# Gated cross-attention block with a quantised feed-forward layer, chunk by chunk

A Trainium2 kernel in raw Bass, and a series of changes to it. Each change is traced through the code, then its result is given.

The kernel walks the batch in `CH` chunks of four pairs, and `pace` gives each engine the same sequence of steps: a peeled head, a `Fori` loop over two chunks per pass, and a peeled tail. In one step the engines work on several chunks at once: `now` in attention, `nxt` in the row maxima, `new` in normalisation and projection, and `old` in the second half of the feed-forward layer. The sync engine loads, spreads the bf16 parts of q and k into rows, and stores; the tensor engine does matmuls and transposes into PSUM; the scalar engine does `Exp`, `Gelu` and copies; Pool splits and rounds; the vector engine does statistics, maxima, scaling and residuals. All order between engines comes from counting semaphores: `after` waits for a count per chunk, and `after_turn` for a count per use of one of two slots. The on-chip buffers that a chunk's DMAs write, and `y_t`, have two slots, chosen by the parity of the chunk.

## The inputs

The reference program's inputs, by name, type and shape:

~~~text
x: float32 [128, 64, 128]
ctx_1024: float32 [128, 64, 128]
mask_Bx1x1xS2_if1: int32 [128, 1, 1, 64]
g_xattn: float32 [1]
g_ffn: float32 [1]
L0_xattn_w_q: float32 [128, 128]
L0_xattn_b_q: float32 [128]
L0_xattn_w_k: float32 [128, 128]
L0_xattn_b_k: float32 [128]
L0_xattn_w_v: float32 [128, 128]
L0_xattn_b_v: float32 [128]
L0_xattn_w_o: float32 [128, 128]
L0_xattn_b_o: float32 [128]
L0_ffn_w1: float32 [512, 128]
L0_ffn_b1: float32 [512]
L0_ffn_w2: float32 [128, 512]
L0_ffn_b2: float32 [128]
~~~

## The kernel

This version passes the check below. Parts that the changes do not touch are left out, as marked.

~~~python
from contextlib import ExitStack
import numpy as np
import concourse.bass as bass
from concourse import mybir
F32 = mybir.dt.float32
BF16 = mybir.dt.bfloat16
I32 = mybir.dt.int32
ALU = mybir.AluOpType
ACT = mybir.ActivationFunctionType
AX = mybir.AxisListType
P = 128
H = 16
HP = H // 2
DK = 8
PAIRS = 4
TOK = PAIRS * P
HALF = TOK // 2
S = 64
HID = 512
SLOT = 64
TERMS = ((0, 0), (0, 1), (1, 0), (1, 1), (0, 2), (2, 0))
MASK_ROW = DK * len(TERMS)
MAX_ROW = MASK_ROW + 3
VW = 2 * 2 * DK + 2
VN = 96
VROW = (HP - 1) * VW + VN
NEG = 1e9
ROUND = 1.5 * 2.0 ** 23
EPS = 1e-5
SPREAD_DMAS = 4 * len(TERMS) + 4
MAX_DMAS = 12
def bf16_parts(value, n=3):
    parts = []
    for _ in range(n):
        bits = np.float32(value).view(np.uint32)
        bits = np.uint32((int(bits) + 0x7FFF + ((int(bits) >> 16) & 1)) & 0xFFFF0000)
        part = float(bits.view(np.float32))
        parts.append(part)
        value -= part
    assert value == 0
    return parts
class Chunk:
    def __init__(self, k, off):
        self.k, self.off = k, off
    def plus(self, n):
        return Chunk(self.k, self.off + n)
    def count(self, per, n):
        return self.k * (2 * per) + (self.off * per + n)
    def turn_count(self, per):
        return self.k * per + (self.off // 2 + 1) * per
    @property
    def slot(self):
        return self.off % 2
    def exists(self, chunks):
        return not isinstance(self.k, int) or 0 <= self.off < chunks
def flamingo_kernel(nc, x, ctx, mask, g_xattn, g_ffn, wq, bq, wk, bk, wv, bv, wo, bo, w1, b1, w2, b2, out):
    B, _, D = x.shape
    CH = B // (2 * PAIRS)
    assert D == P and CH % 2 == 0 and CH >= 8
    x_v = x.rearrange("(c j b) s d -> c (b s) j d", j=PAIRS, b=2)
    ctx_v = ctx.rearrange("(c j b) s d -> c (b s) j d", j=PAIRS, b=2)
    out_v = out.rearrange("(c j b) s d -> c (b s) j d", j=PAIRS, b=2)
    mask_v = mask.rearrange("b x y s -> (x y b s)")
    neg_parts = bf16_parts(NEG)
    with ExitStack() as stack:
        def sb(name, shape, dt=F32):
            return stack.enter_context(nc.sbuf_tensor(name, shape, dt))
        def psum(name, shape, dt=F32):
            return stack.enter_context(nc.psum_tensor(name, shape, dt))
        def sem(name):
            return stack.enter_context(nc.semaphore(name))
        ident = sb("ident", [P, P])
        ident_b = sb("ident_b", [P, P], BF16)
        ones_f = sb("ones_f", [P, P])
        minus_half = sb("minus_half", [P, PAIRS])
        w_raw = sb("w_raw", [P, 4, P])
# ... lines 77 to 97 left out
        mask_neg = sb("mask_neg", [P, 3, S], BF16)
        mask_heads = sb("mask_heads", [3 * H, 2, CH * HALF], BF16)
        zero_rows = sb("zero_rows", [3, H * HALF], BF16)
        one_rows = sb("one_rows", [3, H * HALF], BF16)
# ... lines 102 to 157 left out
        x_in = [sem(f"x_in{i}") for i in range(2)]
        ctx_in = [sem(f"ctx_in{i}") for i in range(2)]
        mask_in = [sem(f"mask_in{i}") for i in range(2)]
        spread_in = [sem(f"spread_in{i}") for i in range(2)]
        max_in = [sem(f"max_in{i}") for i in range(2)]
        y_stored = [sem(f"y_stored{i}") for i in range(2)]
        ident_0 = sem("ident_0")
        ident_set = sem("ident_set")
        tiles_0 = sem("tiles_0")
        setup_v = sem("setup_v")
        setup_w = sem("setup_w")
        weight_sum = sem("weight_sum")
        w4_T = sem("w4_T")
        w1_T = sem("w1_T")
        w2_T = sem("w2_T")
        weights_ready = sem("weights_ready")
        gates_ready = sem("gates_ready")
        passed = sem("passed")
        keep_ready = sem("keep_ready")
        ln1_stats = sem("ln1_stats")
        ln1_mean = sem("ln1_mean")
        ln1_var = sem("ln1_var")
        ln1_rstd = sem("ln1_rstd")
        xn_ready = sem("xn_ready")
        x_T = sem("x_T")
        xnT_ready = sem("xnT_ready")
        ctx_T = sem("ctx_T")
        ctxT_ready = sem("ctxT_ready")
        q_done = sem("q_done")
        q_ready = sem("q_ready")
        k_done = sem("k_done")
        k_ready = sem("k_ready")
        v_done = sem("v_done")
        v_ready = sem("v_ready")
        split = sem("split")
# ... lines 193 to 208 left out
        x1_ready = sem("x1_ready")
        ln2_step = sem("ln2_step")
        ln2_var = sem("ln2_var")
        ln2_g = sem("ln2_g")
# ... lines 213 to 220 left out
        up_ready = sem("up_ready")
        hid_ready = sem("hid_ready")
        hsum_ready = sem("hsum_ready")
        hs_step = sem("hs_step")
        hs_var = sem("hs_var")
        hs_g = sem("hs_g")
        hs_ready = sem("hs_ready")
        hq_f_ready = sem("hq_f_ready")
        hq_ready = sem("hq_ready")
        hq_T = sem("hq_T")
        hqT_ready = sem("hqT_ready")
        y_done = sem("y_done")
        y_ready = sem("y_ready")
        LN2_STEPS = 2 * PAIRS + 7
        HS_STEPS = PAIRS + 3
        SETUP_DMAS = 15
        def pace(eng, step):
            for i in range(-2, 3):
                step(Chunk(0, i))
            with eng.Fori(0, (CH - 6) // 2) as k:
                for off in (3, 4):
                    step(Chunk(k, off))
            for i in range(CH - 3, CH + 1):
                step(Chunk(0, i))
        def after(eng, semaphore, chunk, per, n):
            value = chunk.count(per, n)
            assert isinstance(value, int) or chunk.off * per + n > 0
            if not isinstance(value, int) or value > 0:
                eng.wait_ge(semaphore, value)
        def after_turn(eng, semaphores, chunk, per):
            value = chunk.turn_count(per)
            assert isinstance(value, int) or chunk.off >= 0
            if not isinstance(value, int) or value > 0:
                eng.wait_ge(semaphores[chunk.slot], value)
        def bare(eng):
            eng.sem_inc(passed, 1)
        block = stack.enter_context(nc.Block())
        @block.sync
        def _(sp):
            def of_chunk(view, c):
                if isinstance(c.k, int):
                    return view[c.off]
                return view[bass.ds(c.k * 2 + c.off, 1)].rearrange("a p j d -> p (a j) d")
            def load(c):
                after(sp, xn_ready, c.plus(-2), PAIRS, PAIRS)
                after(sp, xbo_ready, c.plus(-2), 1, 1)
                sp.dma_start(x_t[c.slot][:, :, :], of_chunk(x_v, c)).then_inc(x_in[c.slot], 16)
                after(sp, ctx_T, c.plus(-2), 1, 1)
                sp.dma_start(ctx_t[c.slot][:, :, :], of_chunk(ctx_v, c)).then_inc(ctx_in[c.slot], 16)
                after(sp, keep_ready, c.plus(-2), 1, 1)
                at = c.off * TOK if isinstance(c.k, int) else c.k * (2 * TOK) + c.off * TOK
                sp.dma_start(mask_t[c.slot][:, :],
                             mask_v[bass.ds(at, TOK)].partition_broadcast(P)).then_inc(mask_in[c.slot], 16)
            def set_rows(c):
                after(sp, t_done, c.plus(-2), 2 * PAIRS, 2 * PAIRS)
                done = spread_in[c.slot]
                at = c.off * HALF if isinstance(c.k, int) else c.k * (2 * HALF) + c.off * HALF
                for b in range(2):
                    row = SLOT * b + MAX_ROW
                    sp.dma_start(q_s[c.slot][row:row + 3, :, :], zero_rows[:, :]).then_inc(done, 16)
                    row = SLOT * b + MASK_ROW
                    sp.dma_start(k_s[c.slot][row:row + 3, :, :, b, :],
                                 mask_heads[:, b, bass.ds(at, HALF)]).then_inc(done, 16)
            def spread(c):
                done = spread_in[c.slot]
                for semaphore, parts, which in ((q_split, q_p, 0), (k_split, k_p, 1)):
                    after(sp, semaphore, c, 1, 1)
                    for n, term in enumerate(TERMS):
                        for b in range(2):
                            row = SLOT * b + DK * n
                            to = (k_s[c.slot][row:row + DK, :, :, b, :] if which
                                  else q_s[c.slot][row:row + DK, :, :])
                            sp.dma_start(to, parts[:, term[which], b * HALF:(b + 1) * HALF]).then_inc(done, 16)
            def maxima(c):
                after(sp, max_ready, c, 1, 1)
                for b in range(2):
                    for n in range(3):
                        row = SLOT * b + MAX_ROW + n
                        for a in range(2):
                            sp.dma_start(q_s[c.slot][row:row + 1, a * HP:(a + 1) * HP, :],
                                         max_p[32 * b:32 * b + 32, n, a * S:(a + 1) * S])\
                              .then_inc(max_in[c.slot], 16)
            def store(c):
                after(sp, y_ready, c, PAIRS, PAIRS)
                sp.dma_start(of_chunk(out_v, c), y_t[c.slot][:, :, :]).then_inc(y_stored[c.slot], 16)
            load(Chunk(0, 0))
# ... lines 307 to 310 left out
            sp.dma_start(w12_raw[:, 1, :], w2).then_inc(weights_in, 16)
            with nc.allow_non_contiguous_dma(reason="128 words, once"):
                sp.dma_start(bq_c[:, :], bq.rearrange("(h d) -> d h", d=DK)).then_inc(weights_in, 16)
                sp.dma_start(bk_c[:, :], bk.rearrange("(h d) -> d h", d=DK)).then_inc(weights_in, 16)
# ... lines 315 to 330 left out
            for n in range(3):
                sp.dma_start(mask_heads[n * H + 1:(n + 1) * H, :, :],
                             mask_heads[n * H:n * H + 1, :, :].rearrange("p b t -> p (b t)").unsqueeze(1)
                             .to_broadcast([1, H - 1, 2 * CH * HALF])).then_inc(rows_set, 16)
            sp.wait_ge(rows_set, 17 * 16)
            def step(i):
                if i.plus(1).exists(CH):
                    maxima(i.plus(1))
                if i.plus(3).exists(CH):
                    load(i.plus(3))
                if i.plus(2).exists(CH):
                    set_rows(i.plus(2))
                    spread(i.plus(2))
                if i.plus(-1).exists(CH):
                    store(i.plus(-1))
            pace(sp, step)
            for i in range(2):
                sp.wait_ge(y_stored[i], 16 * CH // 2)
        @block.tensor
        def _(pe):
            pe.wait_ge(ident_set, 2)
            pe.wait_ge(weights_in, 16 * SETUP_DMAS)
            for n in range(4):
# ... lines 354 to 391 left out
                                                    start=True, stop=True)
                    last.then_inc(t_done, 1)
            def values(c, j):
                if j == 0:
                    after(pe, v_ready, c, 2, 2)
                after(pe, att_ready, c, PAIRS, j)
                for f in range(2):
                    after(pe, exp_done, c, 2 * PAIRS, 2 * j + f + 1)
                    for n in range(HP // 2):
                        hp = f * (HP // 2) + n
                        last = nc.tensor.matmul(o_ps[:, hp * VW:hp * VW + VN], probs[j % 2][:, hp, :, :],
                                                v_s[c.slot][:, j, hp * VW:hp * VW + VN], start=True, stop=True)
                last.then_inc(o_done, 1)
            def hidden_T(c, j):
                after(pe, hq_ready, c, PAIRS, j + 1)
                if j == 0:
                    after(pe, xqT_ready, c.plus(1), 1, 0)
                after(pe, y_ready, c, PAIRS, j)
                for n in range(HID // P):
                    last = nc.tensor.transpose(qT_ps[:, n * P:(n + 1) * P], hq[j % 2][:, n * P:(n + 1) * P],
                                               ident_b[:, :])
                last.then_inc(hq_T, 1)
            def down(c, j):
                after(pe, hqT_ready, c, PAIRS, j + 1)
                for n in range(HID // P):
                    last = nc.tensor.matmul(y_out, hqT[j % 2][:, n, :], w2qT[:, n, :],
                                            start=(n == 0), stop=(n == HID // P - 1))
                last.then_inc(y_done, 1)
            def step(i):
                now, nxt, new, old = i, i.plus(1), i.plus(2), i.plus(-1)
                has = [c.exists(CH) for c in (now, nxt, new, old)]
                now_, nxt_, new_, old_ = has
                if now_:
                    scores(now, 0)
                    scores(now, 1)
                    values(now, 0)
                    scores(now, 2)
                    values(now, 1)
                if nxt_:
                    scores_max(nxt, 0)
                if old_:
                    hidden_T(old, 0)
                if now_:
                    scores(now, 3)
                if old_:
                    down(old, 0)
                if now_:
                    values(now, 2)
                if old_:
                    hidden_T(old, 1)
                if nxt_:
                    scores_max(nxt, 1)
                if old_:
                    down(old, 1)
                if now_:
                    values(now, 3)
                if old_:
                    hidden_T(old, 2)
                if nxt_:
                    scores_max(nxt, 2)
                if old_:
                    down(old, 2)
                if nxt_:
                    scores_max(nxt, 3)
                if old_:
                    hidden_T(old, 3)
                if now_:
                    after(pe, att_ready, now, PAIRS, PAIRS)
# ... lines 460 to 463 left out
                if new_:
# ... lines 465 to 469 left out
                    last.then_inc(x_T, 1)
                if nxt_:
                    after(pe, s_maxed, nxt, 2 * PAIRS, 2 * PAIRS)
                    after(pe, attT_ready, nxt, 1, 0)
                    after(pe, k_ready, nxt, 1, 1)
                    bare(pe)
                    nc.tensor.transpose(a_ps[0:SLOT, 0:P], row_max[:, :, :, :].rearrange("p b n j -> p (b n j)"),
                                        ident[:, :]).then_inc(max_T, 1)
                if now_:
                    after(pe, attT_ready, now, 1, 1)
                    after(pe, max_ready, nxt if nxt_ else now, 1, 1)
                    for j in range(PAIRS):
                        last = nc.tensor.matmul(a_ps[:, j * P:(j + 1) * P], attT[:, j * P:(j + 1) * P], woT[:, :],
                                                start=True, stop=True)
                    last.then_inc(wo_done, 1)
                if new_:
# ... lines 486 to 489 left out
                    last.then_inc(ctx_T, 1)
                if old_:
                    down(old, 3)
                if new_:
                    after(pe, ctxT_ready, new, 1, 1)
                    nc.tensor.matmul(b_ps[:, :], wqT[:, :], xnT[:, :], start=True, stop=True).then_inc(q_done, 1)
                    after(pe, x1_ready, nxt, 1, 0)
                    if not now_ and nxt_:
                        after(pe, max_ready, nxt, 1, 1)
                    nc.tensor.matmul(a_ps[:, :], wkT[:, :], ctxT[:, :], start=True, stop=True).then_inc(k_done, 1)
                    after(pe, q_ready, new, 1, 1)
# ... lines 501 to 504 left out
                if now_:
                    after(pe, xq_ready, now, 1, 1)
                    after(pe, y_ready, now, PAIRS, 0)
                    for j in range(PAIRS):
                        last = nc.tensor.transpose(qT_ps[:, j * P:(j + 1) * P], xq[:, j, :], ident_b[:, :])
# ... lines 510 to 514 left out
                    for j in range(PAIRS):
                        if j == 1 and new_:
                            after(pe, v_ready, new, 2, 2)
                        if j >= 2:
# ... lines 519 to 523 left out
        def _(act):
            act.wait_ge(weights_in, 16 * SETUP_DMAS)
            nc.scalar.activation(tanh_g[:, :], gates[:, :], ACT.Tanh).then_inc(gates_ready, 1)
            act.wait_ge(weights_ready, 7)
            def step(i):
                now, new = i, i.plus(2)
                if now.exists(CH):
                    for j in range(PAIRS):
                        after(act, o_done, now, PAIRS, j - 1)
                        for f in range(2):
                            after(act, t_done, now, 2 * PAIRS, 2 * j + f + 1)
                            nc.scalar.activation(probs[j % 2][:, f * (HP // 2):(f + 1) * (HP // 2), :, :], t_ps[f][:, :, :, :], ACT.Exp)\
                              .then_inc(exp_done, 1)
                    after(act, att_T, now, 1, 1)
                    after(act, wo_done, now, 1, 0)
                    nc.scalar.copy(attT[:, :], a_ps[:, :]).then_inc(attT_ready, 1)
                if new.exists(CH):
                    after(act, x_T, new, 1, 1)
                    after(act, q_done, new, 1, 0)
                    nc.scalar.copy(xnT[:, :], b_ps[:, :]).then_inc(xnT_ready, 1)
                    after(act, ctx_T, new, 1, 1)
                    after(act, v_done, new, 1, 0)
                    nc.scalar.copy(ctxT[:, :], b_ps[:, :]).then_inc(ctxT_ready, 1)
                    after(act, q_done, new, 1, 1)
                    after(act, q_split, new, 1, 0)
                    nc.scalar.activation(q_f[:, :], b_ps[:, :], ACT.Identity, bias=bq_c[:, :],
                                         scale=float(DK) ** -0.5).then_inc(q_ready, 1)
                if now.exists(CH):
                    after(act, hs_ready, now, 1, 0)
                    after(act, hq_f_ready, now, PAIRS, 0)
                    for j in range(PAIRS):
                        after(act, up_ready, now, PAIRS, j + 1)
                        nc.scalar.activation(hid[:, j, :], up[:, j, :], ACT.Gelu).then_inc(hid_ready, 1)
                    for j in range(PAIRS):
                        after(act, hid_ready, now, PAIRS, j + 1)
                        after(act, hsum_ready, now, PAIRS, j)
                        nc.scalar.activation(square[:, :], hid[:, j, :], ACT.Square,
                                             accum_out=hsum[:, j:j + 1]).then_inc(hsum_ready, 1)
            pace(act, step)
        @block.gpsimd
        def _(pool):
            nc.gpsimd.memset(ident[:, :], 0.0).then_inc(ident_0, 1)
            nc.gpsimd.memset(ident_b[:, :], 0.0).then_inc(ident_0, 1)
            pool.wait_ge(ident_0, 2)
            for m in (ident, ident_b):
                nc.gpsimd.affine_select(out=m[:, :], in_=m[:, :], compare_op=ALU.not_equal, fill=1.0, base=0,
                                        pattern=[[-1, P]], channel_multiplier=1).then_inc(ident_set, 1)
            nc.gpsimd.memset(minus_half[:, :], -0.5).then_inc(ident_set, 1)
            nc.gpsimd.memset(zero_rows[:, :], 0.0).then_inc(tiles_0, 1)
            nc.gpsimd.memset(one_rows[:, :], 1.0).then_inc(tiles_0, 1)
            for i in range(2):
                nc.gpsimd.memset(k_s[i][:, :, :, :, :], 0.0).then_inc(tiles_0, 1)
            pool.wait_ge(weights_ready, 9)
            pool.wait_ge(ident_set, 3)
            def inv_root(to, src, ready, c, done):
                after(pool, ready, c, 1, 1)
                nc.gpsimd.tensor_tensor(to, src, minus_half[:, :], ALU.pow).then_inc(done, 1)
            def halves(tile):
                return tile.rearrange("p (j b s) -> p b j s", j=PAIRS, b=2)
            def parts_of(src, parts, ready, c, sent, done):
                def part(n):
                    return parts[:, n, :].rearrange("p (b j s) -> p b j s", j=PAIRS, b=2)
                left = rest[:, :].rearrange("p (b j s) -> p b j s", j=PAIRS, b=2)
                after(pool, ready, c, 1, 1)
                after_turn(pool, spread_in, c.plus(-1), 16 * SPREAD_DMAS)
                bare(pool)
                nc.gpsimd.tensor_scalar(part(0), halves(src[:, :]), 1.0, 0.0, ALU.mult, ALU.add).then_inc(split, 1)
                after(pool, split, c, 6, sent + 1)
                nc.gpsimd.tensor_tensor(left, halves(src[:, :]), part(0), ALU.subtract).then_inc(split, 1)
                after(pool, split, c, 6, sent + 2)
                bare(pool)
                nc.gpsimd.tensor_scalar(part(1), left, 1.0, 0.0, ALU.mult, ALU.add).then_inc(split, 1)
                after(pool, split, c, 6, sent + 3)
                nc.gpsimd.tensor_tensor(part(2), left, part(1), ALU.subtract).then_inc(done, 1)
            def step(i):
                now, new, old = i, i.plus(2), i.plus(-1)
                if old.exists(CH):
                    inv_root(hs[:, 2, :], hs[:, 1, :], hs_var, old, hs_g)
                if new.exists(CH):
                    inv_root(rstd1[:, :], var1[:, :], ln1_var, new, ln1_rstd)
                if old.exists(CH):
                    after(pool, hs_ready, old, 1, 1)
                    for j in range(PAIRS):
                        after(pool, hq_ready, old, PAIRS, max(j - 1, 0))
                        bare(pool)
                        nc.gpsimd.tensor_scalar(hq_f[j % 2][:, :], hid[:, j, :], hs[:, 5, j:j + 1], ROUND,
                                                ALU.mult, ALU.add).then_inc(hq_f_ready, 1)
                        after(pool, hq_f_ready, old, PAIRS, j + 1)
                        after(pool, hq_T, old, PAIRS, max(j - 1, 0))
                        bare(pool)
                        nc.gpsimd.tensor_scalar(hq[j % 2][:, :], hq_f[j % 2][:, :], 1.0, -ROUND,
                                                ALU.mult, ALU.add).then_inc(hq_ready, 1)
                if new.exists(CH):
                    parts_of(q_f, q_p, q_ready, new, 0, q_split)
                if now.exists(CH):
                    inv_root(ln2[:, 3, :], ln2[:, 2, :], ln2_var, now, ln2_g)
                    after(pool, ln2_ready, now, 1, 1)
                    after(pool, centred_ready, now, 1, 1)
                    for j in range(PAIRS):
                        bare(pool)
                        nc.gpsimd.tensor_scalar(xq_f[:, j, :], centred[:, j, :], ln2[:, 8, j:j + 1], ROUND,
                                                ALU.mult, ALU.add).then_inc(xq_f_ready, 1)
                    after(pool, xq_f_ready, now, PAIRS, PAIRS)
                    after(pool, xq_T, now, 1, 0)
                    bare(pool)
                    nc.gpsimd.tensor_scalar(xq[:, :, :], xq_f[:, :, :], 1.0, -ROUND,
                                            ALU.mult, ALU.add).then_inc(xq_ready, 1)
                    after(pool, x1_ready, now, 1, 1)
                    nc.gpsimd.tensor_tensor(x1_b2[now.slot][:, :, :], x1[:, :, :],
                                            b2_b[:, :].unsqueeze(1).to_broadcast([P, PAIRS, P]),
                                            ALU.add).then_inc(x1b2_ready, 1)
                if new.exists(CH):
                    parts_of(k_f, k_p, k_ready, new, 3, k_split)
                    after_turn(pool, x_in, new, 16)
                    nc.gpsimd.tensor_tensor(x_bo[new.slot][:, :, :], x_t[new.slot][:, :, :],
                                            bo_b[:, :].unsqueeze(1).to_broadcast([P, PAIRS, P]),
                                            ALU.add).then_inc(xbo_ready, 1)
            pace(pool, step)
        @block.vector
        def _(dve):
            nc.vector.memset(ones_f[:, :], 1.0).then_inc(tiles_0, 1)
            for i in range(2):
# ... lines 646 to 689 left out
            nc.vector.tensor_scalar(bq_c[:, :], bq_c[:, :], float(DK) ** -0.5, None, ALU.mult)\
              .then_inc(weights_ready, 1)
            dve.wait_ge(gates_ready, 1)
            nc.vector.tensor_scalar(bo_b[:, :], bo_b[:, :], tanh_g[:, 0:1], None, ALU.mult).then_inc(weights_ready, 1)
            nc.vector.tensor_scalar(b2_b[:, :], b2_b[:, :], tanh_g[:, 1:2], None, ALU.mult).then_inc(weights_ready, 1)
            nc.vector.tensor_copy(bv_b[:, :].rearrange("p (n a d) -> p n a d", a=2, d=DK),
                                  bv_raw[:, :].rearrange("p (a n d) -> p n a d", a=2, d=DK))\
              .then_inc(weights_ready, 1)
            nc.vector.tensor_scalar(w_inv[:, 0:1], w_inv[:, 0:1], 1.0 / 127, None, ALU.mult).then_inc(weights_ready, 1)
            nc.vector.tensor_scalar(w_inv[:, 1:2], w_inv[:, 1:2], 1.0 / 127, tanh_g[:, 1:2], ALU.mult, ALU.mult)\
              .then_inc(weights_ready, 1)
            dve.wait_ge(weights_ready, 12)
            def moments(c):
                after_turn(dve, x_in, c, 16)
                for j in range(PAIRS):
                    nc.vector.bn_stats(stats1[:, j, :], x_t[c.slot][:, j, :]).then_inc(ln1_stats, 1)
                for j in range(PAIRS):
                    if j == 0:
                        after(dve, ln1_stats, c, PAIRS, PAIRS)
                        bare(dve)
                    nc.vector.bn_aggr(mv1[:, j, :], stats1[:, j, :]).then_inc(ln1_mean, 1)
                after(dve, ln1_mean, c, PAIRS, PAIRS)
                nc.vector.tensor_scalar(var1[:, :], mv1[:, :, 1], EPS, None, ALU.add).then_inc(ln1_var, 1)
            def normalise(c):
                after_turn(dve, mask_in, c, 16)
                after(dve, k_ready, c, 1, 0)
                nc.vector.tensor_scalar(keep[:, :], mask_t[c.slot][:, :], 0.0, None, ALU.not_equal)\
                  .then_inc(keep_ready, 1)
                after(dve, ln1_rstd, c, 1, 1)
                after(dve, x_T, c, 1, 0)
                for j in range(PAIRS):
                    nc.vector.tensor_scalar(xn[:, j, :], x_t[c.slot][:, j, :], mv1[:, j, 0:1], rstd1[:, j:j + 1],
                                            ALU.subtract, ALU.mult).then_inc(xn_ready, 1)
            def attended(c, j):
                after(dve, o_done, c, PAIRS, j + 1)
                o = o_ps[:, 0:HP * VW].rearrange("p (n w) -> p n w", w=VW)
                nc.vector.reciprocal(inv_sum[:, :, :], o[:, :, VW - 2:VW]).then_inc(inv_ready, 1)
                after(dve, inv_ready, c, PAIRS, j + 1)
                if j == 0:
                    after(dve, att_T, c, 1, 0)
                for a in range(2):
                    for b in range(2):
                        at = (2 * b + a) * DK
                        last = nc.vector.tensor_tensor(
                            att[b * S:(b + 1) * S, j, a * HP * DK:(a + 1) * HP * DK].rearrange("p (n d) -> p n d", d=DK),
                            o[a * S:(a + 1) * S, :, at:at + DK],
                            inv_sum[a * S:(a + 1) * S, :, b:b + 1].to_broadcast([S, HP, DK]), ALU.mult)
                last.then_inc(att_ready, 1)
            def maxima(c, j):
                if j == 0:
                    after(dve, max_T, c, 1, 0)
                for f in range(2):
                    after(dve, s_done, c, 2 * PAIRS, 2 * j + f + 1)
                    nc.vector.tensor_reduce(
                        row_max[:, :, f * (HP // 2):(f + 1) * (HP // 2), j].rearrange("p b n -> p n b"),
                        s_ps[f][:, :, :, :], AX.X, ALU.max).then_inc(s_maxed, 1)
# ... lines 746 to 753 left out
                after(dve, max_step, c, 3, 2)
                nc.vector.tensor_copy(max_p[:, 1, :], max_rest[:, :]).then_inc(max_step, 1)
                after(dve, max_step, c, 3, 3)
                nc.vector.tensor_tensor(max_p[:, 2, :], max_rest[:, :], max_p[:, 1, :], ALU.subtract)\
                  .then_inc(max_ready, 1)
            def residual(c):
                after(dve, wo_done, c, 1, 1)
                after(dve, xbo_ready, c, 1, 1)
                after(dve, x1b2_ready, c, 1, 0)
                nc.vector.scalar_tensor_tensor(
                    x1[:, :, :].rearrange("p j d -> p (j d)"), a_ps[:, :], tanh_g[:, 0:1],
                    x_bo[c.slot][:, :, :].rearrange("p j d -> p (j d)"), ALU.mult, ALU.add).then_inc(x1_ready, 1)
            def quantise_in(c):
                after(dve, x1_ready, c, 1, 1)
                for j in range(PAIRS):
                    nc.vector.bn_stats(stats2[:, j, :], x1[:, j, :]).then_inc(ln2_step, 1)
                for j in range(PAIRS):
                    if j == 0:
                        after(dve, ln2_step, c, LN2_STEPS, PAIRS)
                        bare(dve)
                    nc.vector.bn_aggr(mv2[:, j, :], stats2[:, j, :]).then_inc(ln2_step, 1)
                after(dve, ln2_step, c, LN2_STEPS, 2 * PAIRS)
                after(dve, xq_f_ready, c, PAIRS, 0)
                for j in range(PAIRS):
                    last = nc.vector.tensor_scalar(centred[:, j, :], x1[:, j, :], mv2[:, j, 0:1], None, ALU.subtract)
                last.then_inc(centred_ready, 1)
                var, inv_var, z, g, top, amax, inv, ratio, factor = (ln2[:, n, :] for n in range(9))
                nc.vector.tensor_scalar(var, mv2[:, :, 1], EPS, None, ALU.add).then_inc(ln2_step, 1)
                after(dve, ln2_step, c, LN2_STEPS, 2 * PAIRS + 1)
                nc.vector.reciprocal(inv_var, var).then_inc(ln2_step, 1)
                after(dve, ln2_step, c, LN2_STEPS, 2 * PAIRS + 2)
                nc.vector.tensor_tensor(ratio, mv2[:, :, 1], inv_var, ALU.mult).then_inc(ln2_step, 1)
                after(dve, ln2_step, c, LN2_STEPS, 2 * PAIRS + 3)
                nc.vector.scalar_tensor_tensor(z, ratio, 1e-6, var, ALU.add, ALU.mult).then_inc(ln2_var, 1)
                after(dve, centred_ready, c, 1, 1)
                nc.vector.tensor_reduce(top, centred[:, :, :], AX.X, ALU.max, apply_absolute_value=True)\
                  .then_inc(ln2_step, 1)
                after(dve, ln2_g, c, 1, 1)
                after(dve, ln2_step, c, LN2_STEPS, 2 * PAIRS + 4)
                nc.vector.tensor_tensor(amax, top, g, ALU.mult).then_inc(ln2_step, 1)
                after(dve, ln2_step, c, LN2_STEPS, 2 * PAIRS + 5)
                nc.vector.tensor_scalar(amax, amax, EPS, None, ALU.max).then_inc(ln2_step, 1)
                after(dve, ln2_step, c, LN2_STEPS, 2 * PAIRS + 6)
                nc.vector.reciprocal(inv, amax).then_inc(ln2_step, 1)
                nc.vector.tensor_scalar(in_scale[:, :], amax, w_inv[:, 0:1], None, ALU.mult)
                after(dve, ln2_step, c, LN2_STEPS, 2 * PAIRS + 7)
                nc.vector.scalar_tensor_tensor(factor, g, 127.0, inv, ALU.mult, ALU.mult).then_inc(ln2_ready, 1)
            def project(c):
# ... lines 802 to 816 left out
            def hidden(c):
                after(dve, xq_T, c, 1, 1)
                after(dve, h_done, c, PAIRS, 0)
                nc.vector.tensor_copy(xqT[:, :], qT_ps).then_inc(xqT_ready, 1)
                for j in range(PAIRS):
                    after(dve, h_done, c, PAIRS, j + 1)
                    after(dve, hid_ready, c, PAIRS, j + 1 - PAIRS)
                    after(dve, ln2_ready, c, 1, 1)
                    nc.vector.scalar_tensor_tensor(up[:, j, :], (a_ps, b_ps)[j % 2][:, :], in_scale[:, j:j + 1],
                                                   b1_b[:, :], ALU.mult, ALU.add).then_inc(up_ready, 1)
            def quantise_hidden(c):
# ... lines 828 to 843 left out
                nc.vector.scalar_tensor_tensor(factor, g, 127.0, inv, ALU.mult, ALU.mult).then_inc(hs_ready, 1)
            def hidden_T(c, j):
                after(dve, hq_T, c, PAIRS, j + 1)
                after(dve, y_done, c, PAIRS, max(j - 1, 0))
                nc.vector.tensor_copy(hqT[j % 2][:, :, :].rearrange("p t d -> p (t d)"), qT_ps)\
                  .then_inc(hqT_ready, 1)
            def result(c, j):
                if j == 0:
                    after_turn(dve, y_stored, c.plus(-2), 16)
                    after(dve, x1b2_ready, c, 1, 1)
                    after(dve, hs_ready, c, 1, 1)
                after(dve, y_done, c, PAIRS, j + 1)
                nc.vector.scalar_tensor_tensor(y_t[c.slot][:, j, :], y_out, hs[:, 6, j:j + 1],
                                               x1_b2[c.slot][:, j, :], ALU.mult, ALU.add).then_inc(y_ready, 1)
            def step(i):
                now, nxt, new, old = i, i.plus(1), i.plus(2), i.plus(-1)
                now_, nxt_, new_, old_ = (c.exists(CH) for c in (now, nxt, new, old))
                if new_:
                    moments(new)
                if old_:
                    quantise_hidden(old)
                if now_:
                    attended(now, 0)
                    attended(now, 1)
                if nxt_:
                    maxima(nxt, 0)
                if old_:
                    hidden_T(old, 0)
                    result(old, 0)
                if now_:
                    attended(now, 2)
                if old_:
                    hidden_T(old, 1)
                if nxt_:
                    maxima(nxt, 1)
                if old_:
                    result(old, 1)
                if now_:
                    attended(now, 3)
                if new_:
                    normalise(new)
                if old_:
                    hidden_T(old, 2)
                if nxt_:
                    maxima(nxt, 2)
                if old_:
                    result(old, 2)
                if nxt_:
                    maxima(nxt, 3)
                if old_:
                    hidden_T(old, 3)
                if nxt_:
                    max_parts(nxt)
                if now_:
                    residual(now)
                    quantise_in(now)
                if old_:
                    result(old, 3)
                if new_:
                    project(new)
                if now_:
                    hidden(now)
            pace(dve, step)
_INS = ["x", "ctx_1024", "mask_Bx1x1xS2_if1", "g_xattn", "g_ffn", "L0_xattn_w_q", "L0_xattn_b_q", "L0_xattn_w_k",
        "L0_xattn_b_k", "L0_xattn_w_v", "L0_xattn_b_v", "L0_xattn_w_o", "L0_xattn_b_o", "L0_ffn_w1", "L0_ffn_b1",
        "L0_ffn_w2", "L0_ffn_b2"]
def kernel(**inputs):
    import concourse.bacc as _bacc
    from concourse.bass_utils import run_bass_kernel_spmd as _run
    nc = _bacc.Bacc("TRN2", target_bir_lowering=False, num_devices=1)
    arrays, args = {}, []
    for name in _INS:
        a = np.ascontiguousarray(inputs[name])
        arrays[f"in_{name}"] = a
        args.append(nc.dram_tensor(f"in_{name}", a.shape, mybir.dt.from_np(a.dtype), kind="ExternalInput").ap())
    shape = arrays["in_x"].shape
    args.append(nc.dram_tensor("out_0", shape, F32, kind="ExternalOutput").ap())
# ... lines 921 to 924 left out
~~~

## The check

Each version is built for the chip and then run in the instruction-level simulator with its race detector on. The run must end, and the outputs must be finite and agree with the reference within bounds. A version can fail by a data race (a PSUM bank conflict among them), a semaphore race, a deadlock, NaN or inf, wrong values, a read of memory that it has not written, or a refusal by the build. The simulator fills memory that was never written with NaN and refuses most reads of bytes that still belong to an earlier tile.

## Change 1, to the kernel above

~~~diff
--- before.py
+++ after.py
@@ -56,7 +56,7 @@
 def flamingo_kernel(nc, x, ctx, mask, g_xattn, g_ffn, wq, bq, wk, bk, wv, bv, wo, bo, w1, b1, w2, b2, out):
     B, _, D = x.shape
     CH = B // (2 * PAIRS)
-    assert D == P and CH % 2 == 0 and CH >= 8
+    assert D == P and CH % 2 == 0 and CH >= 6
     x_v = x.rearrange("(c j b) s d -> c (b s) j d", j=PAIRS, b=2)
     ctx_v = ctx.rearrange("(c j b) s d -> c (b s) j d", j=PAIRS, b=2)
     out_v = out.rearrange("(c j b) s d -> c (b s) j d", j=PAIRS, b=2)
@@ -172,7 +172,6 @@
         w2_T = sem("w2_T")
         weights_ready = sem("weights_ready")
         gates_ready = sem("gates_ready")
-        passed = sem("passed")
         keep_ready = sem("keep_ready")
         ln1_stats = sem("ln1_stats")
         ln1_mean = sem("ln1_mean")
@@ -235,25 +234,23 @@
         HS_STEPS = PAIRS + 3
         SETUP_DMAS = 15
         def pace(eng, step):
-            for i in range(-2, 3):
+            for i in range(-2, 1):
                 step(Chunk(0, i))
-            with eng.Fori(0, (CH - 6) // 2) as k:
-                for off in (3, 4):
+            with eng.Fori(0, (CH - 4) // 2) as k:
+                for off in (1, 2):
                     step(Chunk(k, off))
             for i in range(CH - 3, CH + 1):
                 step(Chunk(0, i))
         def after(eng, semaphore, chunk, per, n):
             value = chunk.count(per, n)
-            assert isinstance(value, int) or chunk.off * per + n > 0
             if not isinstance(value, int) or value > 0:
                 eng.wait_ge(semaphore, value)
         def after_turn(eng, semaphores, chunk, per):
             value = chunk.turn_count(per)
-            assert isinstance(value, int) or chunk.off >= 0
             if not isinstance(value, int) or value > 0:
                 eng.wait_ge(semaphores[chunk.slot], value)
         def bare(eng):
-            eng.sem_inc(passed, 1)
+            eng.wait_ge(ident_set, 3)
         block = stack.enter_context(nc.Block())
         @block.sync
         def _(sp):
~~~

The change peels two fewer chunks before the loop in `pace`, relaxes the `CH` bound, drops the asserts in `after` and `after_turn`, and makes `bare` wait on `ident_set`. Two things are to be checked: whether `pace` runs every chunk from -2 to `CH` exactly once, and whether every loop wait, including `y_stored` for `c.plus(-2)`, has a correct, non-negative target from the first pass.

The head of `pace` runs chunks -2, -1 and 0. The loop makes `(CH - 4) // 2` passes over `off` 1 and 2, so pass k runs chunks 2k + 1 and 2k + 2, from 1 to `CH` - 4, and the tail runs `CH` - 3 to `CH`. `CH` is even, so the ranges meet with no gap or overlap. `exists` is always true in the loop, and the neighbours reach from chunk 0 (`i.plus(-1)`) to `CH` - 1 (`i.plus(3)`), all real. `slot` is `off % 2`, the parity of 2k + `off`.

The smallest printed `after` target in the loop has `off` 0 and n 0, as in `after(pe, y_ready, c, PAIRS, j)` for the old chunk: 8k, which is 0 on the first pass. `result` asks `y_stored` for `off` -2 and -1. There `off // 2 + 1` is 0, so the target is 16k: chunks 2k - 2 and 2k - 1 are the k-th stores of slots 0 and 1.

`bare` waits for `ident_set` 3, which Pool reaches by its own setup instructions, so that wait ends.

Verdict: it passes the check.

Result: the version passed the check.

## Change 2, to the kernel above

~~~diff
--- before.py
+++ after.py
@@ -869,17 +869,17 @@
                     maxima(nxt, 0)
                 if old_:
                     hidden_T(old, 0)
+                if now_:
+                    attended(now, 2)
+                if nxt_:
+                    maxima(nxt, 1)
+                if old_:
                     result(old, 0)
-                if now_:
-                    attended(now, 2)
-                if old_:
                     hidden_T(old, 1)
-                if nxt_:
-                    maxima(nxt, 1)
-                if old_:
-                    result(old, 1)
                 if now_:
                     attended(now, 3)
+                if nxt_:
+                    maxima(nxt, 2)
                 if new_:
                     normalise(new)
                 if old_:
~~~

In the vector `step`, the change moves `result(old, 0)` behind `attended(now, 2)` and `maxima(nxt, 1)`, puts `maxima(nxt, 1)` before `hidden_T(old, 1)`, removes the `result(old, 1)` call and adds a `maxima(nxt, 2)` call before `normalise(new)`. Two things are to be checked: whether each `result` and `maxima` index runs exactly once per step, and whether `s_done` for `maxima(nxt, 1)` can arrive without the `y_ready` increment of `result(old, 0)`.

`maxima(nxt, 2)` now stands before `normalise(new)` and, in an unchanged line, again after `hidden_T(old, 2)`. At `i` = -1 only `nxt` (chunk 0) and `new` exist. Each call reads `s_ps[0]` and `s_ps[1]` and adds 2 to `s_maxed`. The first call on pair 2 brings it to 6; the second waits for `s_done` 5, already met. Pair 3 arrives in the same buffers, counted by `s_done` 7 and 8. The tensor engine cannot hold it back until `s_maxed` 7: in the kernel above only `maxima(nxt, 3)` supplies 7, behind `s_done` 7. So pair 3 is written into `s_ps[0]` while the vector engine reads it again, which the Trainium skill's PSUM page names a bank collision.

From `i` = 1, the tensor engine's `hidden_T(old, 1)` waits for `y_ready` 1 in front of `scores_max(nxt, 1)`, while the vector engine waits for that `s_done` in front of `result(old, 0)`: a circle. The missing `result(old, 1)` would starve `y_ready` 2 as well. Both need `old`, which first exists two steps later, so the race is met first.

Verdict: it fails with a data race.

Result: the version failed with a data race.

~~~text
PsumBankConflict: PSUM bank conflict (core 0): DVE READ(s_ps0) and the earlier PE WRITE(s_ps0) both use PSUM bank 0, partitions 0-31, and nothing orders them: the earlier instruction is PE instruction #82 and engine DVE is only synchronized with PE instructions through #75. Two engines may not access one 2048-byte PSUM bank within the same 32-partition quadrant at the same time, reads included and whether or not their bytes overlap (here partitions 0-63 on PE and 0-127 on DVE): the bank is one single-ported RAM per partition and the hardware does not arbitrate. On trn2 the NEFF runs to completion and NRT reports TRAINIUM_NC_ERROR_TYPE_PSUM_COLLISION (NRT_EXEC_COMPLETED_WITH_ERR, code 1004), a colliding read can return corrupted data and a colliding Activation or DVE write is mostly dropped; measured for every pairing of a PE write, an Activation read or write and a DVE read or write in one block, clean across quadrants and across banks. Order the two with a semaphore wait, or put them on different banks. (neuron-cc's scheduler fences such pairs, in a pass concourse does not run; Tile serializes the accesses to each PSUM bank.)
[cut]
~~~

## Change 3, to the kernel above

~~~diff
--- before.py
+++ after.py
@@ -249,7 +249,6 @@
                 eng.wait_ge(semaphore, value)
         def after_turn(eng, semaphores, chunk, per):
             value = chunk.turn_count(per)
-            assert isinstance(value, int) or chunk.off >= 0
             if not isinstance(value, int) or value > 0:
                 eng.wait_ge(semaphores[chunk.slot], value)
         def bare(eng):
@@ -406,7 +405,7 @@
                 after(pe, hq_ready, c, PAIRS, j + 1)
                 if j == 0:
                     after(pe, xqT_ready, c.plus(1), 1, 0)
-                after(pe, y_ready, c, PAIRS, j)
+                after(pe, hqT_ready, c, PAIRS, j)
                 for n in range(HID // P):
                     last = nc.tensor.transpose(qT_ps[:, n * P:(n + 1) * P], hq[j % 2][:, n * P:(n + 1) * P],
                                                ident_b[:, :])
~~~

The change makes the tensor engine's `hidden_T` wait on `hqT_ready` instead of `y_ready` before its transposes, and drops the assert in `after_turn`. Two things are to be checked: whether `down(c, j)` overwrites `y_out` only after `result(c, j - 1)` has read it, and whether the transposes into `qT_ps` stay clear of any PSUM bank that `result` may still be reading.

`down(c, j)` waits for `hqT_ready` 4c + j + 1, raised by the vector copy in `hidden_T(c, j)`, which stands behind `result(old, j - 1)` for j from 1 to 3 and, for j of 0, behind the previous step's `result(old, 3)`. The Trainium skill's PSUM page gives VectorE a strict FIFO queue, so `y_out` has been read before `down` overwrites it.

The same page gives eight banks of 2 KiB. `t_ps` and `s_ps` (two each), `a_ps` and `b_ps` fill six; `o_ps` reaches 334 fp32, leaving 712 bytes of a seventh. `qT_ps` holds 512 bf16, 1024 bytes, so it takes the eighth. `y_out` is not beside `o_ps`: `values(now, 3)` waits for nothing behind `result(old, 1)`, and the kernel above would collide. So `y_out` shares the bank of `qT_ps`.

At `i` = 1, `hidden_T(old, 1)` waits for `hqT_ready` 1, raised by the copy just before `result(old, 0)`. That `result` waits for `x1b2_ready` 1, `hs_ready` 1 and `y_done` 1, and the last comes from `down(old, 0)`, which precedes these transposes. The tensor engine therefore writes the bank while the vector engine reads `y_out`, and neither waits for the other: a PSUM collision.

Verdict: it fails with a data race.

Result: the version failed with a data race.

~~~text
PsumBankConflict: PSUM bank conflict (core 0): DVE READ(y_ps) and the earlier PE WRITE(y_ps) both use PSUM bank 7, partitions 0-31, and nothing orders them: the earlier instruction is PE instruction #412 and engine DVE is only synchronized with PE instructions through #401. Two engines may not access one 2048-byte PSUM bank within the same 32-partition quadrant at the same time, reads included and whether or not their bytes overlap (here partitions 0-127 on PE and 0-127 on DVE): the bank is one single-ported RAM per partition and the hardware does not arbitrate. On trn2 the NEFF runs to completion and NRT reports TRAINIUM_NC_ERROR_TYPE_PSUM_COLLISION (NRT_EXEC_COMPLETED_WITH_ERR, code 1004), a colliding read can return corrupted data and a colliding Activation or DVE write is mostly dropped; measured for every pairing of a PE write, an Activation read or write and a DVE read or write in one block, clean across quadrants and across banks. Order the two with a semaphore wait, or put them on different banks. (neuron-cc's scheduler fences such pairs, in a pass concourse does not run; Tile serializes the accesses to each PSUM bank.)
[cut]
~~~

## Change 4, on top of change 1

~~~diff
--- before.py
+++ after.py
@@ -172,6 +172,7 @@
         w2_T = sem("w2_T")
         weights_ready = sem("weights_ready")
         gates_ready = sem("gates_ready")
+        passed = sem("passed")
         keep_ready = sem("keep_ready")
         ln1_stats = sem("ln1_stats")
         ln1_mean = sem("ln1_mean")
@@ -250,7 +251,7 @@
             if not isinstance(value, int) or value > 0:
                 eng.wait_ge(semaphores[chunk.slot], value)
         def bare(eng):
-            eng.wait_ge(ident_set, 3)
+            eng.sem_inc(passed, 1)
         block = stack.enter_context(nc.Block())
         @block.sync
         def _(sp):
@@ -617,12 +618,10 @@
                     after(pool, ln2_ready, now, 1, 1)
                     after(pool, centred_ready, now, 1, 1)
                     for j in range(PAIRS):
-                        bare(pool)
                         nc.gpsimd.tensor_scalar(xq_f[:, j, :], centred[:, j, :], ln2[:, 8, j:j + 1], ROUND,
                                                 ALU.mult, ALU.add).then_inc(xq_f_ready, 1)
                     after(pool, xq_f_ready, now, PAIRS, PAIRS)
                     after(pool, xq_T, now, 1, 0)
-                    bare(pool)
                     nc.gpsimd.tensor_scalar(xq[:, :, :], xq_f[:, :, :], 1.0, -ROUND,
                                             ALU.mult, ALU.add).then_inc(xq_ready, 1)
                     after(pool, x1_ready, now, 1, 1)
@@ -701,9 +700,7 @@
                 for j in range(PAIRS):
                     nc.vector.bn_stats(stats1[:, j, :], x_t[c.slot][:, j, :]).then_inc(ln1_stats, 1)
                 for j in range(PAIRS):
-                    if j == 0:
-                        after(dve, ln1_stats, c, PAIRS, PAIRS)
-                        bare(dve)
+                    after(dve, ln1_stats, c, PAIRS, j + 1)
                     nc.vector.bn_aggr(mv1[:, j, :], stats1[:, j, :]).then_inc(ln1_mean, 1)
                 after(dve, ln1_mean, c, PAIRS, PAIRS)
                 nc.vector.tensor_scalar(var1[:, :], mv1[:, :, 1], EPS, None, ALU.add).then_inc(ln1_var, 1)
@@ -765,9 +762,7 @@
                 for j in range(PAIRS):
                     nc.vector.bn_stats(stats2[:, j, :], x1[:, j, :]).then_inc(ln2_step, 1)
                 for j in range(PAIRS):
-                    if j == 0:
-                        after(dve, ln2_step, c, LN2_STEPS, PAIRS)
-                        bare(dve)
+                    after(dve, ln2_step, c, LN2_STEPS, j + 1)
                     nc.vector.bn_aggr(mv2[:, j, :], stats2[:, j, :]).then_inc(ln2_step, 1)
                 after(dve, ln2_step, c, LN2_STEPS, 2 * PAIRS)
                 after(dve, xq_f_ready, c, PAIRS, 0)
~~~

The change makes `bare` increment a restored `passed` semaphore, removes the `bare` calls around `xq_f`, `xq` and both `bn_aggr` loops, and gives each `bn_aggr` its own wait. Two things are to be checked: whether a count of `j + 1` on `ln1_stats` or `ln2_step` proves that `bn_stats` `j` has finished, and whether the `xq_f` and `xq` writes remain ordered by their remaining waits.

In `moments` each of four `bn_stats` adds 1 to `ln1_stats`, and `bn_aggr` j waits for 4c + j + 1. The Trainium skill's PSUM page gives VectorE a strict FIFO queue, so those counts come from `bn_stats` 0 to j. On `ln2_step` a chunk adds `LN2_STEPS` = 15: four `bn_stats`, four `bn_aggr`, then seven more. The `bn_stats` come first, so 15c + j + 1 with j up to 3 is reached by `bn_stats` j alone. `bn_aggr` j reads only row j of `stats1` or `stats2`, so its own count covers all it reads.

`xq_f` is written behind `ln2_ready` and `centred_ready` c + 1, which cover `ln2[:, 8, j:j + 1]` and `centred`. Its old reader has finished: the `xq` write of chunk c - 1 raises `xq_ready`, the transposes follow, `hidden` waits for `xq_T`, and `quantise_in(c)` stands behind it. `xq` reads `xq_f` after `xq_f_ready` 4c + 4 and is overwritten after `xq_T` c, chunk c - 1's transposes. The removed calls waited only for `ident_set`, whose tiles none of these instructions reads. Of the printed instructions still behind a `bare`, only the `max_T` transpose reads an identity tile, and the tensor block opens with `pe.wait_ge(ident_set, 2)`.

Verdict: it passes the check.

Result: the version passed the check.

## Change 5, on top of change 1

~~~diff
--- before.py
+++ after.py
@@ -172,6 +172,7 @@
         w2_T = sem("w2_T")
         weights_ready = sem("weights_ready")
         gates_ready = sem("gates_ready")
+        passed = sem("passed")
         keep_ready = sem("keep_ready")
         ln1_stats = sem("ln1_stats")
         ln1_mean = sem("ln1_mean")
@@ -250,7 +251,7 @@
             if not isinstance(value, int) or value > 0:
                 eng.wait_ge(semaphores[chunk.slot], value)
         def bare(eng):
-            eng.wait_ge(ident_set, 3)
+            eng.sem_inc(passed, 1)
         block = stack.enter_context(nc.Block())
         @block.sync
         def _(sp):
~~~

The change declares the semaphore `passed` again and makes `bare` increment it instead of waiting for `ident_set` to reach 3. Two things are to be checked: whether the increments of `passed` from the tensor, vector and Pool engines need no order among themselves, and whether each instruction behind a `bare` call is fully ordered by the other waits in front of it.

In the printed lines `bare` is called on the tensor engine before the `max_T` transpose, on the vector engine before each chunk's first `bn_aggr` on `stats1` and on `stats2`, and on Pool before its `tensor_scalar` calls. Each call adds 1 to `passed`. No printed line waits on `passed`, so the additions commute, no value of it releases anything, and their order is free.

What goes is the wait for `ident_set` 3. Behind these calls only the transpose reads an identity tile, and the tensor block opens with `pe.wait_ge(ident_set, 2)`, the two `affine_select` counts. The third count is `minus_half`, read in `inv_root` behind Pool's own wait for 3. The other operands keep their waits: the transpose has `s_maxed` for all 8 reductions of `nxt`, and `attT_ready` and `k_ready` for readers of `a_ps`; `bn_aggr` has 4c + 4 on `ln1_stats` and 15c + 4 on `ln2_step`, all four `bn_stats`; Pool has `split`, `spread_in`, `hq_ready`, `hq_f_ready`, `hq_T`, `xq_f_ready` and `xq_T`. Every reader and overwriter stays ordered.

Verdict: it passes the check.

Result: the version passed the check.

## Change 6, to the kernel above

~~~diff
--- before.py
+++ after.py
@@ -586,12 +586,10 @@
                 left = rest[:, :].rearrange("p (b j s) -> p b j s", j=PAIRS, b=2)
                 after(pool, ready, c, 1, 1)
                 after_turn(pool, spread_in, c.plus(-1), 16 * SPREAD_DMAS)
-                bare(pool)
                 nc.gpsimd.tensor_scalar(part(0), halves(src[:, :]), 1.0, 0.0, ALU.mult, ALU.add).then_inc(split, 1)
                 after(pool, split, c, 6, sent + 1)
                 nc.gpsimd.tensor_tensor(left, halves(src[:, :]), part(0), ALU.subtract).then_inc(split, 1)
                 after(pool, split, c, 6, sent + 2)
-                bare(pool)
                 nc.gpsimd.tensor_scalar(part(1), left, 1.0, 0.0, ALU.mult, ALU.add).then_inc(split, 1)
                 after(pool, split, c, 6, sent + 3)
                 nc.gpsimd.tensor_tensor(part(2), left, part(1), ALU.subtract).then_inc(done, 1)
@@ -605,7 +603,6 @@
                     after(pool, hs_ready, old, 1, 1)
                     for j in range(PAIRS):
                         after(pool, hq_ready, old, PAIRS, max(j - 1, 0))
-                        bare(pool)
                         nc.gpsimd.tensor_scalar(hq_f[j % 2][:, :], hid[:, j, :], hs[:, 5, j:j + 1], ROUND,
                                                 ALU.mult, ALU.add).then_inc(hq_f_ready, 1)
                         after(pool, hq_f_ready, old, PAIRS, j + 1)
~~~

The change removes three `bare` calls on the Pool engine, two in `parts_of` and one before the `hq_f` write, leaving the waits in place. Two things are to be checked: whether each affected `tensor_scalar` can directly follow its waits in a form the build accepts, and whether those waits alone protect `q_p`, `k_p`, `rest` and `hq_f[j % 2]` from early reads and overwrites.

`bare` is `eng.sem_inc(passed, 1)`, and `after` issues a separate `eng.wait_ge`. In `parts_of`, `tensor_tensor(left, ...)` already follows `after(pool, split, c, 6, sent + 1)` with nothing between. On the vector engine the `keep` and the first `xn` `tensor_scalar` each follow two waits directly, and the `scalar_tensor_tensor` in `residual` follows three. So an instruction straight behind its waits is a form the kernel already builds.

No printed line waits on `passed`, so the removed calls ordered nothing. `part(0)` overwrites `q_p` or `k_p` after `spread_in` has all 16 * 28 counts of chunk c - 1: 4 DMAs from `set_rows` and 24 from `spread`, the DMAs that read both tiles; `spread` starts them after `q_split` or `k_split`, which `part(2)` raises. `split` gains three per call, six per chunk, and the waits for `sent + 1`, `sent + 2` and `sent + 3` put `rest` behind `part(0)`, `part(1)` behind `rest`, and `part(2)` behind `part(1)`. `rest` is next written behind the following call's `part(0)`, which Pool runs after this call's `part(2)`, its last reader. `hq_f[j % 2]` is rewritten after `hq_ready` 4c + j - 1, when `hq` j - 2 has read it; for j of 0 and 1 the count 4c covers the previous chunk. `hq` j reads it after `hq_f_ready` 4c + j + 1.

Verdict: it passes the check.

Result: the version passed the check.
